# A change to a kernel

A Trainium2 kernel in raw Bass. Each change is traced through the code before it is run; then its result is given, and at the end why.

## The inputs

From the reference program:

~~~python
kernel_name = 'mk_decoder_postln_d1_seqx_r8_3b9038'
~~~

The reference program's inputs, by name, type and shape:

~~~text
x: float32 [4, 256, 256]
itok_BxS_13_99985: int32 [4, 256]
ctx_2048: float32 [4, 256, 256]
L0_attn_Wq: float32 [64, 256]
L0_attn_Wk: float32 [64, 256]
L0_attn_Wv: float32 [256, 256]
L0_attn_Wo: float32 [256, 256]
L0_ffn_Wr: float32 [256, 4]
L0_ffn_br: float32 [4]
L0_ffn_Wg: float32 [4, 256, 1024]
L0_ffn_Wu: float32 [4, 256, 1024]
L0_ffn_Wd: float32 [4, 1024, 256]
~~~

## The kernel

This version passes the check below. Parts that the changes do not touch are left out, as marked.

~~~python
from contextlib import ExitStack
import numpy as np
import concourse.bass as bass
from concourse import mybir
ALU = mybir.AluOpType
ACT = mybir.ActivationFunctionType
AX = mybir.AxisListType
F32 = mybir.dt.float32
F32R = mybir.dt.float32r
BF16 = mybir.dt.bfloat16
I32 = mybir.dt.int32
P = 128
D = 256
DK = D // P
BATCH, SEQ = 4, 256
TOKENS = BATCH * SEQ
CHUNKS = TOKENS // P
RANK = 64
E = 4
# ... lines 20 to 24 left out
T = (TOKENS + E * (P - 1)) // P
EPS = 1e-5
FAR = float(1 << 20)
LOG, TOK, ROW = D, D + E, 264
XL = D + E
QKW = DK * 2 * RANK
REGION = TOKENS
BLOCKS2 = E * (REGION // P) + 1
PIECE = 512
GU = DK * 2 * FQ
CHUNK = GU + (FQ // P) * D
SLOTS = 3
CW = E + D + E
EARLY = 3
# ... lines 39 to 46 stand in the diff
    scr1 = nc.dram_tensor("x1_sorted", (T * P, ROW), F32).ap()
    scr2 = nc.dram_tensor("x2_sorted", (BLOCKS2 * P, ROW), F32).ap()
    with ExitStack() as ctx:
        def sb(name, shape, dt=F32):
            return ctx.enter_context(nc.sbuf_tensor(name, shape, dt))
        def sem(name):
            return ctx.enter_context(nc.semaphore(name))
# ... lines 54 to 59 left out
        rows = sb("rows", [P, T, ROW])
        buf = sb("buf", [P, T, ROW])
# ... lines 62 to 65 left out
        br_all = sb("br_all", [P, E])
        logit = sb("logit", [P, T, E])
        nmr = sb("nmr", [P, 2])
        mv2 = sb("mv2", [P, T, 2])
        ve2 = sb("ve2", [P, T])
        nm2 = sb("nm2", [P, T])
        rstd2 = sb("rstd2", [P, T])
        nmr2 = sb("nmr2", [P, T])
        padrow = sb("padrow", [P, ROW])
        ident = sb("ident", [P, P])
        below = sb("below", [P, P], BF16)
        ones = sb("ones", [P, P], BF16)
# ... lines 78 to 82 left out
        begins = sb("begins", [P, E, CHUNKS])
# ... lines 84 to 88 left out
        prio = sb("prio", [P, E])
        mhalf = sb("mhalf", [P, T])
        idf = sb("idf", [P, CHUNKS])
        ge1 = sb("ge1", [P, E + 1, CHUNKS])
        m1 = sb("m1", [P, CHUNKS, E], BF16)
        m1cum = sb("m1cum", [P, CHUNKS + 1, E], BF16)
        pos1 = sb("pos1", [P, CHUNKS, E])
# ... lines 96 to 109 stand in the diff
        count3 = sb("count3", [P, 3, BLOCKS])
        slot_of = sb("slot_of", [P, BLOCKS])
        shift = sb("shift", [P, BLOCKS + 1])
        step_of = sb("step_of", [P, BLOCKS])
# ... lines 114 to 123 left out
        stats = sb("stats", [P, 2, 6])
        mv = sb("mv", [P, 2, 2, 2])
        rstd = sb("rstd", [P, 2, 2])
        lmax = sb("lmax", [P, T])
        lw = sb("lw", [P, T, E + 1])
        lwmax = sb("lwmax", [P, T])
# ... lines 130 to 151 left out
        CTXN, CTX = E * DK * D, E * DK * CW
        phase2 = w_hi[:, HALF + CTXN:HALF + CTXN + CTX + 4 * D].bitcast(F32)
        ctx_f = phase2[:, 0:CTX]
        ctx4 = ctx_f.rearrange("p (e k n) -> p e k n", e=E, k=DK)
# ... lines 156 to 158 left out
        def x2s(t, part):
            o = t * 2 * D + part * D
            return xr[:, o:o + D]
        bank = [ctx.enter_context(nc.psum_tensor(f"bank{i}", [P, 512], F32)) for i in range(8)]
# ... lines 163 to 169 stand in the diff
        d_aqk, d_avo, d_xT0, d_xT, d_x, d_ids, d_wr = (
            sem(n) for n in ("d_aqk", "d_avo", "d_xT0", "d_xT", "d_x", "d_ids", "d_wr"))
        d_init1, d_init2 = sem("d_init1"), sem("d_init2")
        d_chunk = [sem(f"d_chunk{i}") for i in range(SLOTS)]
        d_rows = [sem(f"d_rows{t}") for t in range(T)]
        d_scat1, d_scat2, d_out = [sem(f"d_scat1_{i}") for i in range(2)], [sem(f"d_scat2_{i}") for i in range(2)], sem("d_out")
        d_ctx = sem("d_ctx")
        consts = sem("consts")
        pad_ready = sem("pad_ready")
        wvo_done, wvo_copied = sem("wvo_done"), sem("wvo_copied")
        m1_ready, r1_done, route1 = sem("m1_ready"), sem("r1_done"), sem("route1")
        qk_done, z_done, s_done, t_done, o_done = (sem(n) for n in ("qk_done", "z_done", "s_done", "t_done", "o_done"))
        qk_copied, z_copied, exp_done, aT_copied = (sem(n) for n in ("qk_copied", "z_copied", "exp_done", "aT_copied"))
        negmax_ready, o_read = sem("negmax_ready"), sem("o_read")
        var_ready, rstd_ready, row_ready = sem("var_ready"), sem("rstd_ready"), sem("row_ready")
        split_hi, split_lo = sem("split_hi"), sem("split_lo")
        dve_step = sem("dve_step")
        x_done, xhi_done, xlo_done, g_done = (sem(n) for n in ("x_done", "xhi_done", "xlo_done", "g_done"))
        silu_done, h_done, ht_done, hhi_done, hlo_done = (
            sem(n) for n in ("silu_done", "h_done", "ht_done", "hhi_done", "hlo_done"))
        y_done, y_read = sem("y_done"), sem("y_read")
        d_ctxn = sem("d_ctxn")
        br_done, wrc_ready, m_done, router = (
            sem(n) for n in ("br_done", "wrc_ready", "m_done", "router"))
# ... lines 194 to 200 stand in the diff
        lexp_done, topw_ready = sem("lexp_done"), sem("topw_ready")
        out_ready = sem("out_ready")
        LN1, LN3 = 0, CHUNKS
        PIECES = CHUNK // PIECE
# ... lines 205 to 209 left out
                q, e = divmod(n, E)
                o = ((q % 2) * E + e) * CHUNK + i * PIECE
                got.append((stage[:, n % SLOTS, i * PIECE:(i + 1) * PIECE], w_hi[:, o:o + PIECE], w_lo[:, o:o + PIECE]))
            return got
# ... lines 214 to 227 stand in the diff
        def _(sp):
            xT_rows = xT_in.rearrange("p (k n) -> p k n", k=DK)
            def load_chunk(n):
                if n >= SLOTS:
                    sp.wait_ge(split_lo, pieces_to(n - SLOTS + 1))
                sp.dma_start(stage[:, n % SLOTS, :], wffn_in[n]).then_inc(d_chunk[n % SLOTS], 16)
            sp.dma_start(awt[:, 0:QKW], aw[:, 0:QKW]).then_inc(d_aqk, 16)
            sp.dma_start(xT[:, :, 0:SEQ], xT_rows[:, :, 0:SEQ]).then_inc(d_xT0, 16)
            sp.dma_start(awt[:, QKW:], aw[:, QKW:]).then_inc(d_avo, 16)
            sp.dma_start(xT[:, :, SEQ:], xT_rows[:, :, SEQ:]).then_inc(d_xT, 16)
# ... lines 238 to 250 stand in the diff
            for t in range(EARLY):
                sorted_rows(t)
# ... lines 253 to 258 stand in the diff
                return sp.value_load(row2[0:1, t:t + 1], min_val=0, max_val=(BLOCKS2 - 1) * P)
            def routed_row(t, r):
                sp.dma_start(rows[:, t, :], scr2[bass.ds(r, P), :]).then_inc(d_rows[t], 16)
            sp.wait_ge(row_table, 1)
            r = [first_row(t) for t in range(EARLY)]
            sp.wait_ge(d_scat2[0], 16 * ROUTED)
            for t in range(EARLY):
                routed_row(t, r[t])
            sp.wait_ge(row_table, 2)
            r = {t: first_row(t) for t in range(EARLY, EARLY + 2)}
            sp.wait_ge(d_scat2[1], 16 * (T - ROUTED))
            for t in range(EARLY, T):
# ... lines 271 to 275 left out
            sp.wait_ge(d_out, 16 * T)
        @block.gpsimd
        def _(pool):
            def const(ins):
                ins.then_inc(consts, 1)
                const.n += 1
# ... lines 282 to 288 left out
            const(g.memset(ones_f[:], 1.0))
            const(g.memset(ones32[:], 1.0))
            const(g.memset(shift[:, 0:1], 0.0))
            const(g.memset(mhalf[:], -0.5))
            const(g.memset(lw[:], 0.5))
            const(g.memset(buf[:, :, LOG:ROW], 0.0))
            const(g.iota(tile_no[:], pattern=[[1, T]], base=0, channel_multiplier=0,
                         allow_small_or_imprecise_dtypes=True))
            const(g.iota(tile_no1[:], pattern=[[1, T]], base=1, channel_multiplier=0,
                         allow_small_or_imprecise_dtypes=True))
            const(g.iota(begins[:], pattern=[[REGION, E], [P, CHUNKS]], base=0, channel_multiplier=0,
                         allow_small_or_imprecise_dtypes=True))
            const(g.iota(ends[:], pattern=[[REGION, E], [P, CHUNKS]], base=P, channel_multiplier=0,
                         allow_small_or_imprecise_dtypes=True))
            const(g.iota(expert_of[:].rearrange("p (e c) -> p e c", e=E), pattern=[[1, E], [0, CHUNKS]], base=0,
                         channel_multiplier=0, allow_small_or_imprecise_dtypes=True))
            const(g.iota(expert_from[:], pattern=[[CHUNKS, E - 1]], base=CHUNKS, channel_multiplier=0,
# ... lines 306 to 313 stand in the diff
                                  pattern=[[-1, P]], channel_multiplier=1))
            const(g.affine_select(out=below[:], in_=below[:], compare_op=ALU.is_gt, fill=0.0, base=0,
                                  pattern=[[1, P]], channel_multiplier=-1))
            const(g.iota(buf[:, 0:CHUNKS, TOK], pattern=[[P, CHUNKS]], base=0, channel_multiplier=1,
                         allow_small_or_imprecise_dtypes=True))
            assert const.n == CONSTS
            def split(k):
                _, _, src, hi, lo = all_pieces[k]
                pool.wait_ge(split_hi, k + 1)
                g.tensor_tensor(out=lo, in0=src, in1=hi.bitcast(F32), op=ALU.subtract).then_inc(split_lo, 1)
            def root(n, buf, i):
                pool.wait_ge(var_ready, n + 1)
                g.tensor_tensor(out=rstd[:, buf, i:i + 1], in0=mv[:, buf, i, 1:2], in1=mhalf[:, 0:1],
                                op=ALU.pow).then_inc(rstd_ready, 1)
            def scatter1(c):
                pool.wait_ge(row_ready, c + 1)
                g.indirect_dma_start(out=scr1, out_offset=bass.IndirectOffsetOnAxis(ap=slot1[:, c:c + 1], axis=0),
                                     in_=buf[:, c, :], in_offset=None, bounds_check=T * P - 1,
                                     oob_is_err=False).then_inc(d_scat1[c // (2 * SORTED)], 16)
            done = 0
            for _ in range(POOL_SPLITS[0]):
# ... lines 335 to 337 left out
            pool.wait_ge(d_init1, 16)
            for b in range(BATCH):
                for i in range(2):
                    root(LN1 + 2 * b + i, b % 2, i)
                for i in range(2):
                    scatter1(2 * b + i)
                for _ in range(POOL_SPLITS[b + 1]):
# ... lines 345 to 350 stand in the diff
                g.tensor_scalar(out=ve2[:, a:b], in0=mv2[:, a:b, 1], scalar1=EPS, scalar2=None,
                                op0=ALU.add).then_inc(pool_step, 1)
# ... lines 353 to 358 stand in the diff
                pool.wait_ge(nm2_ready, n + 1)
                g.tensor_tensor(out=nmr2[:, a:b], in0=nm2[:, a:b], in1=rstd2[:, a:b],
                                op=ALU.mult).then_inc(nmr2_ready, 1)
            def scatter2(t):
                pool.wait_ge(slot_ready, GROUP_OF[t] + 1)
                pool.wait_ge(x2_ready, t + 1)
# ... lines 365 to 383 stand in the diff
                    if q < NQ - 1:
                        for k in quarter_pieces(q + 1, t):
                            split(k)
            root(LN3, 0, 0)
            for t in range(T):
# ... lines 389 to 391 left out
                g.indirect_dma_start(out=out, out_offset=bass.IndirectOffsetOnAxis(ap=outidx[:, t:t + 1], axis=0),
                                     in_=buf[:, t, 0:D], in_offset=None, bounds_check=TOKENS - 1,
                                     oob_is_err=False).then_inc(d_out, 16)
        @block.tensor
        def _(pe):
            mm, tr = nc.tensor.matmul, nc.tensor.transpose
            def split_mm(dst, xhi, xlo, whi, wlo, start, stop):
# ... lines 399 to 404 stand in the diff
                for k in range(DK):
# ... lines 406 to 411 stand in the diff
            pe.wait_ge(d_avo, 16)
            for d in range(DK):
                for k in range(DK):
                    last = mm(pW[:, d * D:(d + 1) * D], wv[:, k, d * P:(d + 1) * P], woT[:, k, :],
                              start=k == 0, stop=k == DK - 1)
            last.then_inc(wvo_done, 1)
            pe.wait_ge(consts, CONSTS)
            pe.wait_ge(m1_ready, CHUNKS)
            R1 = pR1[:, 0:CHUNKS * E]
            mm(R1, below[:], m1[:].rearrange("p c e -> p (c e)"), start=True, stop=False)
            mm(R1, ones[:], m1cum[:, 0:CHUNKS, :].rearrange("p c e -> p (c e)"), start=False, stop=True)
            mm(pR1[:, 64:64 + E], ones[:], m1cum[:, CHUNKS, :], start=True, stop=True)
            mm(pR1[:, 72:72 + E], ones[:], m1cum[:, 2 * SORTED, :], start=True, stop=True).then_inc(r1_done, 1)
            pe.wait_ge(d_wr, 32)
            for k in range(DK):
                mm(pWrSum, ones_f[:], wr[:, k, :], start=k == 0, stop=k == DK - 1)
            mm(pBr, one_row[:], br[:], start=True, stop=True).then_inc(br_done, 1)
            def ctx_router():
# ... lines 430 to 432 left out
                for e in range(E):
                    for f in range(DK):
                        o = (e * DK + f) * E
                        for k in range(DK):
                            last = mm(pM[:, o:o + E], ctxn[:, e, k, f * P:(f + 1) * P], wrc[:, k, :],
                                      start=k == 0, stop=k == DK - 1)
                last.then_inc(m_done, 1)
            def z_of(b):
# ... lines 441 to 443 left out
                for i in range(2):
                    for k in range(DK):
                        o = b * SEQ + i * P
                        last = mm(pZ[:, i * D:(i + 1) * D], xT[:, k, o:o + P], wvo[:, k, :],
                                  start=k == 0, stop=k == DK - 1)
                last.then_inc(z_done, 1)
            def scores(b):
# ... lines 451 to 453 left out
                for i in range(2):
                    last = mm(pS[b % 2][:, i * SEQ:(i + 1) * SEQ], qk[:, b % 2, 0, i * P:(i + 1) * P],
                              qk[:, b % 2, 1, :], start=True, stop=True)
                last.then_inc(s_done, 1)
            def turn(b):
# ... lines 459 to 461 left out
                for j in range(2):
                    for i in range(2):
                        last = tr(pT[:, j * SEQ + i * P:j * SEQ + (i + 1) * P],
                                  at[:, b % 2, i, j * P:(j + 1) * P], ident[:])
                last.then_inc(t_done, 1)
            def mix(b):
# ... lines 468 to 470 left out
                for i in range(2):
                    if b >= 1:
                        pe.wait_ge(o_read, 2 * (b - 1) + i + 1)
                    for j in range(2):
                        last = mm(pO[i][:, 0:D], aT[:, b % 2, j, i * P:(i + 1) * P],
                                  zt[:, b % 2, j, :], start=j == 0, stop=j == 1)
                    last.then_inc(o_done, 1)
# ... lines 478 to 496 left out
            def tx(t):
                pe.wait_ge(d_rows[t], 16)
                if t >= 2:
                    pe.wait_ge(x1_copied, t - 1)
                for k in range(DK):
                    last = tr(pX[t % 2][:, k * P:(k + 1) * P], rows[:, t, k * P:(k + 1) * P], ident[:])
                last.then_inc(x_done, 1)
            def up(t):
                off = ctx_off(t)
# ... lines 506 to 508 left out
                for k in range(DK):
                    last = mm(pG[t % 2][:, 0:E + D], x1T[t % 2][:, k * P:(k + 1) * P], ctx_f[:, bass.ds(off + k * CW, E + D)],
                              start=k == 0, stop=k == DK - 1)
                last.then_inc(g_done, 1)
            def th(t):
                pe.wait_ge(h_done, t + 1)
                if t >= 1:
                    pe.wait_ge(h1_copied, t)
                for k in range(DK):
# ... lines 518 to 530 stand in the diff
                pe.wait_ge(mask_ready, n + 1)
# ... lines 532 to 538 stand in the diff
            pe.wait_ge(router, 2)
            pe.wait_ge(tables, 1)
# ... lines 541 to 546 stand in the diff
                    th(i - 1)
                    down(i - 2)
                    tx(i)
                    tx(i + 1)
                    up(i)
                else:
                    if i + 1 < T and i + 1 != EARLY:
# ... lines 554 to 569 stand in the diff
                    pe.wait_ge(xlo_done, t - 1)
                for k in range(DK):
                    last = tr(fX[t % 2][:, k * P:(k + 1) * P], rows[:, t, k * P:(k + 1) * P], ident[:])
                last.then_inc(x_done, 1)
# ... lines 574 to 577 left out
            def fup(j):
                q, t = items[j]
                off = w_off(j)
                if t == 0:
                    pe.wait_ge(split_lo, (q + 1) * Q_PIECES)
                if q == 0:
                    pe.wait_ge(xlo_done, t + 1)
                if j >= 2:
                    pe.wait_ge(h_done, T + j - 1)
                for k in range(DK):
                    w = bass.ds(off + ((q % 2) * E * CHUNK + k * 2 * FQ), 2 * FQ)
                    last = split_mm(fA[j % 2][:, :], x2s(t, 0)[:, k * P:(k + 1) * P], x2s(t, 1)[:, k * P:(k + 1) * P],
                                    w_hi[:, w], w_lo[:, w], k == 0, k == DK - 1)
                last.then_inc(g_done, 1)
            def fth(j):
# ... lines 593 to 595 left out
                for k in range(FQ // P):
                    last = tr(fH[j % 2][:, k * P:(k + 1) * P], hid[:, (T + j) % 2, k * P:(k + 1) * P], ident[:])
                last.then_inc(ht_done, 1)
            def fdown(j):
                q, t = items[j]
                pe.wait_ge(hlo_done, j + 1)
                if j >= 2:
                    pe.wait_ge(y_read, T + j - 1)
                b = j % 2
                off = offs.pop(j)
                for k in range(FQ // P):
                    w = bass.ds(off + ((q % 2) * E * CHUNK + GU + k * D), D)
                    last = split_mm(fY[j % 2][:, 0:D], hT[:, b, 0, k * P:(k + 1) * P], hT[:, b, 1, k * P:(k + 1) * P],
                                    w_hi[:, w], w_lo[:, w], k == 0, k == FQ // P - 1)
                last.then_inc(y_done, 1)
# ... lines 611 to 630 left out
        def _(act):
# ... lines 632 to 635 left out
            def copy_qk(b):
# ... lines 637 to 639 left out
                for w in range(2):
                    a(qk[:, b % 2, w, :], pQK[w * RANK:(w + 1) * RANK, 0:SEQ], ACT.Copy).then_inc(qk_copied, 1)
            def copy_z(b):
# ... lines 643 to 645 left out
                a(zt[:, b % 2, :, :].rearrange("p c d -> p (c d)"), pZ[:, :], ACT.Copy).then_inc(z_copied, 1)
# ... lines 647 to 653 left out
            def split(k):
                n, _, src, hi, _ = all_pieces[k]
                act.wait_ge(d_chunk[n % SLOTS], 16 * (n // SLOTS + 1))
                if n >= E:
                    act.wait_ge(y_done, T + (n // E - 1) * T)
                a(hi, src, ACT.Copy).then_inc(split_hi, 1)
            act.wait_ge(consts, CONSTS)
# ... lines 661 to 673 left out
            for b in range(BATCH):
# ... lines 675 to 677 left out
                a(aT[:, b % 2, :, :].rearrange("p j i -> p (j i)"), pT[:, :], ACT.Copy).then_inc(aT_copied, 1)
                if b + 1 < BATCH:
                    exps(b + 1)
                if b + 2 < BATCH:
                    copy_qk(b + 2)
# ... lines 683 to 692 stand in the diff
            a(ctx4[:, :, :, 0:E], wrc[:].unsqueeze(1).broadcast_to([P, E, DK, E]), ACT.Copy).then_inc(router, 1)
            act.wait_ge(m_done, 1)
            a(ctx4[:, :, :, E + D:CW], pM.rearrange("p (e k n) -> p e k n", e=E, k=DK), ACT.Copy).then_inc(router, 1)
            def x1copy(t):
# ... lines 697 to 699 left out
                a(x1T[t % 2], pX[t % 2][:, 0:D], ACT.Copy).then_inc(x1_copied, 1)
            def silu(t):
# ... lines 702 to 704 left out
                a(rows[:, t, LOG:LOG + E], pG[t % 2][:, 0:E], ACT.Copy)
                a(gate[:, t % 2, :], pG[t % 2][:, E:E + D], ACT.Silu).then_inc(silu_done, 1)
            def h1copy(t):
                act.wait_ge(ht_done, t + 1)
                if t >= 2:
# ... lines 710 to 719 stand in the diff
                    h1copy(i - 1)
                    x1copy(i)
                    x1copy(i + 1)
                    silu(i)
                else:
                    if i + 1 < T and i + 1 != EARLY:
                        x1copy(i + 1)
                    if i < T:
                        silu(i)
                    if 1 <= i:
# ... lines 730 to 737 stand in the diff
            def fsilu(j):
                act.wait_ge(g_done, T + j + 1)
                act.wait_ge(h_done, T + j - 1)
                a(gate[:, (T + j) % 2, :], fA[j % 2][:, 0:FQ], ACT.Silu).then_inc(silu_done, 1)
            def fhhi(j):
                act.wait_ge(ht_done, T + j + 1)
                act.wait_ge(y_done, T + j - 1)
                a(hT[:, j % 2, 0, :], fH[j % 2][:, 0:FQ], ACT.Copy).then_inc(hhi_done, 1)
            def norm_row(t):
                act.wait_ge(nmr_ready, t + 1)
                a(buf[:, t, 0:D], buf[:, t, 0:D], ACT.Identity, bias=nmr[:, t % 2:t % 2 + 1],
                  scale=rstd[:, t % 2, 0:1]).then_inc(out_ready, 1)
            fxhi(0)
            for i in range(len(items) + 4):
                if i == EARLY:
# ... lines 753 to 771 left out
                if i == T:
                    a(lexp[:], rows[:, :, LOG:LOG + E], ACT.Exp).then_inc(lexp_done, 1)
        @block.vector
        def _(dve):
            v = nc.vector
            steps = [0]
            def step(ins):
                steps[0] += 1
                ins.then_inc(dve_step, 1)
                dve.wait_ge(dve_step, steps[0])
            def per_block(counts):
                return counts.unsqueeze(2).broadcast_to([P, E, CHUNKS])
            def by_expert(row):
                return row.rearrange("p (e c) -> p e c", e=E)
# ... lines 786 to 788 left out
            def early_flags(counts):
                step(v.tensor_tensor(out=by_expert(whole[:]), in0=per_block(counts), in1=ends[:], op=ALU.is_ge))
                running(nth[:], whole[:])
# ... lines 792 to 816 left out
            def maxes(b):
                dve.wait_ge(s_done, b + 1)
                v.tensor_reduce(out=negmax[:, b % 2, :], in_=pS[b % 2][:, :].rearrange("p (i j) -> p i j", i=2),
                                axis=AX.X, op=ALU.max, negate=True).then_inc(negmax_ready, 1)
# ... lines 821 to 853 left out
            v.tensor_tensor(out=slot1[:], in0=key1[:], in1=moved[:], op=ALU.add).then_inc(route1, 1)
# ... lines 855 to 860 left out
            def row_moments(b, i):
                c = 2 * b + i
                row = buf[:, c, 0:D]
                dve.wait_ge(o_done, c + 1)
                v.scalar_tensor_tensor(out=row, in0=pO[i][:, 0:D], scalar=rinv[:, b % 2, i:i + 1],
                                       in1=row, op0=ALU.mult, op1=ALU.add).then_inc(o_read, 1)
# ... lines 867 to 870 left out
            def row_norm(b, i):
                dve.wait_ge(rstd_ready, LN1 + 2 * b + i + 1)
                row = buf[:, 2 * b + i, 0:D]
                v.scalar_tensor_tensor(out=row, in0=row, scalar=mv[:, b % 2, i, 0:1],
                                       in1=rstd[:, b % 2, i:i + 1].broadcast_to([P, D]),
                                       op0=ALU.subtract, op1=ALU.mult).then_inc(row_ready, 1)
# ... lines 877 to 885 left out
            def hidden(t):
                dve.wait_ge(silu_done, t + 1)
                if t >= 2:
                    dve.wait_ge(ht_done, t - 1)
# ... lines 890 to 898 stand in the diff
                if t in GROUP_ENDING:
                    last.then_inc(aggr2_ready, 1)
            def choose(n):
# ... lines 902 to 947 stand in the diff
                                     in1=tile_no[:, 0:w].unsqueeze(2).broadcast_to([P, w, BLOCKS]), op=ALU.is_le))
                step(v.tensor_reduce(out=block_no[:, a:b], in_=is_slot[:, a:b, :], axis=AX.X, op=ALU.add))
                v.scalar_tensor_tensor(out=row2[:, a:b], in0=block_no[:, a:b], scalar=float(P), in1=ones_f[:, 0:w],
                                       op0=ALU.mult, op1=ALU.mult).then_inc(row_table, 1)
                step(v.tensor_tensor(out=past[:, a:b, :], in0=block_no[:, a:b].unsqueeze(2).broadcast_to([P, w, E - 1]),
                                     in1=expert_from[:].unsqueeze(1).broadcast_to([P, w, E - 1]), op=ALU.is_ge))
                step(v.tensor_reduce(out=expert[:, a:b], in_=past[:, a:b, :], axis=AX.X, op=ALU.add))
                v.scalar_tensor_tensor(out=off2[:, a:b], in0=expert[:, a:b], scalar=float(CHUNK), in1=ones_f[:, 0:w],
# ... lines 956 to 999 stand in the diff
                v.tensor_tensor(out=hid[:, (T + j) % 2, :], in0=fA[j % 2][:, FQ:2 * FQ], in1=gate[:, (T + j) % 2, :],
                                op=ALU.mult).then_inc(h_done, 1)
            def fhlo(j):
                dve.wait_ge(hhi_done, j + 1)
                v.tensor_tensor(out=hT[:, j % 2, 1, :], in0=fH[j % 2][:, 0:FQ],
                                in1=hT[:, j % 2, 0, :].bitcast(F32), op=ALU.subtract).then_inc(hlo_done, 1)
            def fsum(j):
                q, t = items[j]
                dve.wait_ge(y_done, T + j + 1)
                if q == 0:
                    v.tensor_copy(acc[:, t, :], fY[j % 2][:, 0:D]).then_inc(y_read, 1)
                elif q < NQ - 1:
                    v.tensor_tensor(out=acc[:, t, :], in0=fY[j % 2][:, 0:D], in1=acc[:, t, :],
                                    op=ALU.add).then_inc(y_read, 1)
                if q == NQ - 2:
                    dve.wait_ge(y_read, T + j + 1)
                    step(v.scalar_tensor_tensor(out=acc[:, t, :], in0=acc[:, t, :], scalar=topw[:, t:t + 1],
                                                in1=rows[:, t, 0:D], op0=ALU.mult, op1=ALU.add))
            def gates():
                dve.wait_ge(lexp_done, 1)
                step(v.reduce_sum(lsum[:], lexp[:], AX.X))
                step(v.reciprocal(topw[:], lsum[:]))
                step(v.tensor_copy(outidx[:], rows[:, :, TOK]))
            def finish(t):
                dve.wait_ge(y_done, T + len(items) - T + t + 1)
                r = buf[:, t, 0:D]
                v.scalar_tensor_tensor(out=r, in0=fY[(len(items) - T + t) % 2][:, 0:D], scalar=topw[:, t:t + 1],
                                       in1=acc[:, t, :], op0=ALU.mult, op1=ALU.add).then_inc(y_read, 1)
                dve.wait_ge(y_read, len(items) + t + 1)
                step(v.bn_stats(stats[:, t % 2, :], r))
                step(v.bn_aggr(mv[:, t % 2, 0, :], stats[:, t % 2, :]))
                variance_eps(t % 2, 0).then_inc(var_ready, 1)
            def finish_norm(t):
                dve.wait_ge(rstd_ready, LN3 + t + 1)
                if t >= 2:
# ... lines 1035 to 1041 stand in the diff
                    fxlo(i)
# ... lines 1043 to 1049 stand in the diff
                    if 1 <= i <= len(items):
                        fhlo(i - 1)
                if 2 <= i <= len(items) + 1 - T:
                    fsum(i - 2)
# ... lines 1054 to 1095 left out
~~~

## The check

Each version is built for the chip and then run in the instruction-level simulator with its race detector on. The run must end, and the outputs must be finite and agree with the reference within bounds. A version can fail by a data race, a semaphore race, a deadlock, NaN or inf, wrong values, a read of memory that it has not written, or a refusal by the build. The simulator fills memory that was never written with NaN and refuses most reads of bytes that still belong to an earlier tile.

## Change 1, to the kernel above

~~~diff
--- before.py
+++ after.py
@@ -39,8 +39,10 @@
 LATE = T - EARLY
 SORTED = BATCH - 1
 ROUTED = 7
+WHOLE1 = -(-(TOKENS - E * (P - 1)) // P)
 BLOCKS = E * CHUNKS
-GROUPS = [(0, 4), (4, 7), (7, 9), (9, 11)]
+GROUPS = [(0, 3), (3, 5), (5, 7), (7, 9), (9, 11)]
+ADDED_BY_PE = (T - 2, T - 1)
 GROUP_OF = {t: n for n, (a, b) in enumerate(GROUPS) for t in range(a, b)}
 GROUP_ENDING = {b - 1: n for n, (a, b) in enumerate(GROUPS)}
 def route_kernel(nc, aw, xT_in, x_in, ids_in, wr_in, br_in, ctx_in, ctxn_in, wffn_in, out):
@@ -96,14 +98,13 @@
         key1 = sb("key1", [P, CHUNKS])
         moved = sb("moved", [P, CHUNKS])
         slot1 = sb("slot1", [P, CHUNKS], I32)
-        m2 = sb("m2", [P, T, E], BF16)
-        base8 = sb("base8", [P, T + 2, E], BF16)
+        m2 = sb("m2", [P, T, E + 1], BF16)
+        base8 = sb("base8", [P, T + 2, E + 1], BF16)
         prio2 = sb("prio2", [P, T, E])
-        pos2 = sb("pos2", [P, T, E])
-        slot2f = sb("slot2f", [P, T])
+        pos2 = sb("pos2", [P, T, E + 1])
         slot2 = sb("slot2", [P, T], I32)
         valid = sb("valid", [P, T])
-        far = sb("far", [P, T])
+        nrs2 = sb("nrs2", [P, T])
         whole = sb("whole", [P, BLOCKS])
         nth = sb("nth", [P, BLOCKS])
         flags = sb("flags", [P, 3, BLOCKS])
@@ -163,7 +164,7 @@
         pQK, pZ, pS, pT, pR1, pW = bank[0], bank[1], bank[2:4], bank[4], bank[6], bank[7]
         pO = [bank[5], bank[7]]
         pX, pG, pH, pY = [bank[0], bank[7]], [bank[1], bank[5]], bank[2], [bank[3], bank[4]]
-        pR = bank[6][:, 0:(T + 2) * E].rearrange("p (t e) -> p t e", e=E)
+        pR = bank[6][:, 0:(T + 2) * (E + 1)].rearrange("p (t e) -> p t e", e=E + 1)
         pWrSum, pBr, pM = bank[5][:, 0:E], bank[5][:, 8:8 + E], pR1[:, 160:160 + E * DK * E]
         fX = [bank[0], bank[7]]
         fA, fH, fY = [bank[1], bank[5]], [bank[2], bank[6]], [bank[3], bank[4]]
@@ -194,7 +195,8 @@
         aggr_ready, x1_copied, h1_copied = sem("aggr_ready"), sem("x1_copied"), sem("h1_copied")
         aggr2_ready, rstd2_ready, nmr2_ready, nm2_ready = (
             sem(n) for n in ("aggr2_ready", "rstd2_ready", "nmr2_ready", "nm2_ready"))
-        pool_step, lw_half = sem("pool_step"), sem("lw_half")
+        pool_step, valid_step, valid_ready = sem("pool_step"), sem("valid_step"), sem("valid_ready")
+        nrs_ready, shift2_ready = sem("nrs_ready"), sem("shift2_ready")
         x2_ready, nmr_ready = sem("x2_ready"), sem("nmr_ready")
         mask_ready, r_done, slot_ready = (sem(n) for n in ("mask_ready", "r_done", "slot_ready"))
         tables, row_table = sem("tables"), sem("row_table")
@@ -214,14 +216,14 @@
         all_pieces = [(n, i) + p for n in range(NQ * E) for i, p in enumerate(piece_list(n))]
         Q_PIECES = E * PIECES
         ACT_SPLITS = [2, 1, 3, 2, 2, 2]
-        POOL_SPLITS = [4, 1, 1, 1, 5]
+        POOL_SPLITS = [4, 0, 0, 0, 8]
         assert sum(ACT_SPLITS) == sum(POOL_SPLITS) == Q_PIECES
         share = [0, 1, 1, 2, 1, 2, 1, 2, 1, 1, 0]
         assert sum(share) == Q_PIECES and len(share) == T
         def quarter_pieces(q, t):
             a = q * Q_PIECES + sum(share[:t])
             return range(a, a + share[t])
-        CONSTS = 22
+        CONSTS = 23
         items = [(q, t) for q in range(NQ) for t in range(T)]
         block = ctx.enter_context(nc.Block())
         @block.sync
@@ -238,13 +240,16 @@
             load_chunk(0)
             sp.dma_start(buf[:, 0:CHUNKS, 0:D], x_in.rearrange("p (c d) -> p c d", c=CHUNKS)).then_inc(d_x, 16)
             sp.wait_ge(pad_ready, 1)
-            sp.dma_start(scr1.rearrange("(p r) c -> p r c", p=P),
-                         padrow[:].unsqueeze(1).broadcast_to([P, T, ROW])).then_inc(d_init1, 16)
+            sp.dma_start(scr1[WHOLE1 * P:T * P, :].rearrange("(p r) c -> p r c", p=P),
+                         padrow[:].unsqueeze(1).broadcast_to([P, T - WHOLE1, ROW])).then_inc(d_init1, 16)
             load_chunk(1)
             sp.dma_start(ctxn, ctxn_in.rearrange("p (e k f) -> p e k f", e=E, k=DK)).then_inc(d_ctxn, 16)
             load_chunk(2)
             sp.dma_start(ctx4[:, :, :, E:E + D], ctx_in.rearrange("p (e k d) -> p e k d", e=E, k=DK)).then_inc(d_ctx, 16)
             load_chunk(3)
+            pads2 = scr2.rearrange("(p r) c -> p r c", p=P)
+            HALF2 = BLOCKS2 // 2
+            sp.dma_start(pads2[:, 0:HALF2, :], padrow[:].unsqueeze(1).broadcast_to([P, HALF2, ROW])).then_inc(d_init2, 16)
             def sorted_rows(t):
                 sp.dma_start(rows[:, t, :], scr1[t * P:(t + 1) * P, :]).then_inc(d_rows[t], 16)
             sp.wait_ge(d_scat1[0], 16 * 2 * SORTED)
@@ -253,6 +258,8 @@
             sp.wait_ge(d_scat1[1], 16 * (CHUNKS - 2 * SORTED))
             for t in range(EARLY, T):
                 sorted_rows(t)
+            sp.dma_start(pads2[:, HALF2:BLOCKS2, :],
+                         padrow[:].unsqueeze(1).broadcast_to([P, BLOCKS2 - HALF2, ROW])).then_inc(d_init2, 16)
             for n in range(E, E + SLOTS):
                 load_chunk(n)
             def first_row(t):
@@ -306,8 +313,9 @@
                          allow_small_or_imprecise_dtypes=True))
             const(g.iota(prio[:], pattern=[[-1, E]], base=E, channel_multiplier=0,
                          allow_small_or_imprecise_dtypes=True))
-            const(g.iota(base8[:], pattern=[[0, T + 2], [REGION // P, E]], base=0, channel_multiplier=0,
+            const(g.iota(base8[:, :, 0:E], pattern=[[0, T + 2], [REGION // P, E]], base=0, channel_multiplier=0,
                          allow_small_or_imprecise_dtypes=True))
+            const(g.memset(base8[:, :, E:E + 1], FAR / P))
             pool.wait_ge(consts, const.n)
             g.memset(padrow[:, TOK:TOK + 1], FAR).then_inc(pad_ready, 1)
             const(g.affine_select(out=ident[:], in_=ident[:], compare_op=ALU.is_equal, fill=0.0, base=0,
@@ -345,6 +353,15 @@
                     split(done)
                     done += 1
             assert done == Q_PIECES
+            def validity():
+                for t in range(T):
+                    pool.wait_ge(d_rows[t], 16)
+                g.tensor_copy(buf[:, :, TOK], rows[:, :, TOK]).then_inc(valid_step, 1)
+                g.tensor_scalar(out=valid[:], in0=rows[:, :, TOK], scalar1=float(TOKENS), scalar2=None,
+                                op0=ALU.is_lt).then_inc(valid_step, 1)
+                pool.wait_ge(valid_step, 2)
+                g.tensor_tensor(out=prio2[:], in0=prio[:].unsqueeze(1).broadcast_to([P, T, E]),
+                                in1=valid[:].unsqueeze(2).broadcast_to([P, T, E]), op=ALU.mult).then_inc(valid_ready, 1)
             def root2(n):
                 a, b = GROUPS[n]
                 pool.wait_ge(aggr2_ready, n + 1)
@@ -353,6 +370,8 @@
                 pool.wait_ge(pool_step, n + 1)
                 g.tensor_tensor(out=rstd2[:, a:b], in0=ve2[:, a:b], in1=mhalf[:, a:b],
                                 op=ALU.pow).then_inc(rstd2_ready, 1)
+                if b > ROUTED:
+                    return
                 g.tensor_scalar(out=nm2[:, a:b], in0=mv2[:, a:b, 0], scalar1=-1.0, scalar2=None,
                                 op0=ALU.mult).then_inc(nm2_ready, 1)
                 pool.wait_ge(rstd2_ready, n + 1)
@@ -365,19 +384,18 @@
                 g.indirect_dma_start(out=scr2, out_offset=bass.IndirectOffsetOnAxis(ap=slot2[:, t:t + 1], axis=0),
                                      in_=buf[:, t, :], in_offset=None, bounds_check=E * REGION - 1,
                                      oob_is_err=False).then_inc(d_scat2[t // ROUTED], 16)
-            pool.wait_ge(d_init2, 16)
+            validity()
             root2(0)
-            for t in range(3):
-                scatter2(t)
             root2(1)
-            for t in range(3, 6):
+            pool.wait_ge(d_init2, 32)
+            for t in range(0, 3):
                 scatter2(t)
             root2(2)
-            scatter2(6)
-            for t in range(7, 9):
+            for t in range(3, ROUTED):
                 scatter2(t)
             root2(3)
-            for t in range(9, T):
+            root2(4)
+            for t in range(ROUTED, T):
                 scatter2(t)
             for q in range(NQ):
                 for t in range(T):
@@ -399,6 +417,10 @@
                 mm(dst, xhi, whi, start=start, stop=False)
                 mm(dst, xhi, wlo, start=False, stop=False)
                 return mm(dst, xlo, whi, start=False, stop=stop)
+            idle_rhs = ones[:].unsqueeze(1).broadcast_to([P, 4, P])
+            def idle_products(n):
+                for _ in range(n):
+                    mm(bank[2][:, :].rearrange("p (a b) -> p a b", a=4), ones[:], idle_rhs, start=True, stop=True)
             def qk_of(b):
                 if b >= 1:
                     pe.wait_ge(qk_copied, 2 * b)
@@ -406,6 +428,8 @@
                     last = mm(pQK[:, 0:SEQ], wqk[:, k, :], xT[:, k, b * SEQ:(b + 1) * SEQ],
                               start=k == 0, stop=k == DK - 1)
                 last.then_inc(qk_done, 1)
+            pe.wait_ge(consts, CONSTS)
+            idle_products(2)
             pe.wait_ge(d_aqk, 16)
             pe.wait_ge(d_xT0, 16)
             qk_of(0)
@@ -518,13 +542,17 @@
                     last = tr(pH[:, k * P:(k + 1) * P], hid[:, t % 2, k * P:(k + 1) * P], ident[:])
                 last.then_inc(ht_done, 1)
             def down(t):
-                pe.wait_ge(h1_copied, t + 1)
                 if t >= 2:
                     pe.wait_ge(y_read, t - 1)
+                if t in ADDED_BY_PE:
+                    pe.wait_ge(silu_done, t + 1)
+                    mm(pY[t % 2][:, 0:D + E], ident[:], rows[:, t, 0:XL], start=True, stop=False)
+                pe.wait_ge(h1_copied, t + 1)
                 off = offs.pop(t)
                 for k in range(DK):
                     last = mm(pY[t % 2][:, 0:D + E], h1T[t % 2][:, k * P:(k + 1) * P],
-                              ctx_f[:, bass.ds(off + (k * CW + E), D + E)], start=k == 0, stop=k == DK - 1)
+                              ctx_f[:, bass.ds(off + (k * CW + E), D + E)],
+                              start=k == 0 and t not in ADDED_BY_PE, stop=k == DK - 1)
                 last.then_inc(y_done, 1)
             def rank(n):
                 a, b = GROUPS[n]
@@ -532,7 +560,7 @@
                 mm(pR[:, a:b, :], below[:], m2[:, a:b, :], start=False, stop=False, skip_group_check=True)
                 for s in range(a, b):
                     end = T + 2 if s < ROUTED else T + 1
-                    last = mm(pR[:, s + 1:end, :], ones[:], m2[:, s:s + 1, :].broadcast_to([P, end - s - 1, E]),
+                    last = mm(pR[:, s + 1:end, :], ones[:], m2[:, s:s + 1, :].broadcast_to([P, end - s - 1, E + 1]),
                               start=False, stop=s == T - 1, skip_group_check=True)
                 last.then_inc(r_done, 1)
             pe.wait_ge(d_ctx, 16)
@@ -541,6 +569,7 @@
             pe.wait_ge(route1, 1)
             mm(pR[:, :, :], ones[:], base8[:], start=True, stop=False, skip_group_check=True)
             pe.wait_ge(o_read, CHUNKS)
+            idle_products(4)
             tx(0)
             for i in range(T + 2):
                 if i == EARLY:
@@ -554,16 +583,20 @@
                         tx(i + 1)
                     if i < T:
                         up(i)
-                    if i == 7:
-                        rank(0)
                     if 1 <= i <= T:
                         th(i - 1)
                     if i == 10:
-                        rank(1)
+                        rank(2)
                     if 2 <= i:
                         down(i - 2)
-            rank(2)
+                    if i == 6:
+                        rank(0)
+                    if i == 8:
+                        rank(1)
+            idle_products(10)
             rank(3)
+            idle_products(4)
+            rank(4)
             def ftx(t):
                 pe.wait_ge(d_rows[t], 32)
                 if t >= 2:
@@ -683,10 +716,6 @@
                 splits(ACT_SPLITS[2 + b])
                 if b + 2 < BATCH:
                     copy_z(b + 2)
-                if b == 0:
-                    act.wait_ge(pad_ready, 1)
-                    act.dma_start(scr2.rearrange("(p r) c -> p r c", p=P),
-                                  padrow[:].unsqueeze(1).broadcast_to([P, BLOCKS2, ROW])).then_inc(d_init2, 16)
             assert done[0] == Q_PIECES
             a(gate[:, 0, 0:1], ones_f[:, 0:1], ACT.Silu)
             act.wait_ge(wrc_ready, 1)
@@ -710,10 +739,23 @@
                     act.wait_ge(y_done, t - 1)
                 a(h1T[t % 2], pH[:, 0:D], ACT.Copy).then_inc(h1_copied, 1)
             def norm2(t):
-                act.wait_ge(nmr2_ready, GROUP_OF[t] + 1)
+                if t < ROUTED:
+                    act.wait_ge(nmr2_ready, GROUP_OF[t] + 1)
+                else:
+                    act.wait_ge(shift2_ready, t - ROUTED + 1)
                 a(buf[:, t, 0:D], buf[:, t, 0:D], ACT.Identity, bias=nmr2[:, t:t + 1],
                   scale=rstd2[:, t:t + 1]).then_inc(x2_ready, 1)
-            NORMS_AT = {6: (0,), 7: (1, 2), 8: (3,), 9: (4, 5), 10: (6,)}
+            def shift2(n):
+                s, e = GROUPS[n]
+                act.wait_ge(rstd2_ready, n + 1)
+                a(nrs2[:, s:e], rstd2[:, s:e], ACT.Copy, scale=-1.0).then_inc(nrs_ready, 1)
+                act.wait_ge(nrs_ready, n - GROUP_OF[ROUTED] + 1)
+                for t in range(s, e):
+                    a(nmr2[:, t:t + 1], mv2[:, t, 0:1], ACT.Identity, scale=nrs2[:, t:t + 1]).then_inc(shift2_ready, 1)
+            def evict(t):
+                act.wait_ge(y_done, t + 1)
+                a(buf[:, t, 0:XL], pY[t % 2][:, 0:XL], ACT.Copy).then_inc(y_read, 1)
+            NORMS_AT = {6: (0, 1), 7: (2,), 8: (3, 4), 10: (5, 6)}
             x1copy(0)
             for i in range(T + 1):
                 if i == EARLY:
@@ -730,8 +772,12 @@
                         h1copy(i - 1)
                 for t in NORMS_AT.get(i, ()):
                     norm2(t)
-            for t in range(ROUTED, T):
-                norm2(t)
+            for t in ADDED_BY_PE:
+                evict(t)
+            for n in range(GROUP_OF[ROUTED], len(GROUPS)):
+                shift2(n)
+                for t in range(*GROUPS[n]):
+                    norm2(t)
             def fxhi(t):
                 act.wait_ge(x_done, T + t + 1)
                 a(x2s(t, 0), fX[t % 2][:, 0:D], ACT.Copy).then_inc(xhi_done, 1)
@@ -890,9 +936,10 @@
                 v.tensor_tensor(out=hid[:, t % 2, :], in0=pG[t % 2][:, E:E + D], in1=gate[:, t % 2, :],
                                 op=ALU.mult).then_inc(h_done, 1)
             def residual(t):
-                dve.wait_ge(y_done, t + 1)
-                v.tensor_tensor(out=buf[:, t, 0:XL], in0=pY[t % 2][:, 0:XL], in1=rows[:, t, 0:XL],
-                                op=ALU.add).then_inc(y_read, 1)
+                if t not in ADDED_BY_PE:
+                    dve.wait_ge(y_done, t + 1)
+                    v.tensor_tensor(out=buf[:, t, 0:XL], in0=pY[t % 2][:, 0:XL], in1=rows[:, t, 0:XL],
+                                    op=ALU.add).then_inc(y_read, 1)
                 dve.wait_ge(y_read, t + 1)
                 step(v.bn_stats(stats[:, t % 2, :], buf[:, t, 0:D]))
                 last = v.bn_aggr(mv2[:, t, :], stats[:, t % 2, :])
@@ -902,46 +949,28 @@
                 a, b = GROUPS[n]
                 w = b - a
                 lm = buf[:, a:b, LOG:LOG + E]
+                if n == 0:
+                    dve.wait_ge(valid_ready, 1)
                 dve.wait_ge(rstd2_ready, n + 1)
-                if w == 1:
-                    step(v.scalar_tensor_tensor(out=logit[:, a, :], in0=buf[:, a, LOG:LOG + E], scalar=rstd2[:, a:b],
-                                                in1=br_all[:], op0=ALU.mult, op1=ALU.add))
-                    step(v.tensor_reduce(out=lmax[:, a:b], in_=logit[:, a:b, :], axis=AX.X, op=ALU.max))
-                    step(v.scalar_tensor_tensor(out=lw[:, a, 0:E], in0=logit[:, a, :], scalar=lmax[:, a:b],
-                                                in1=prio2[:, a, :], op0=ALU.is_ge, op1=ALU.mult))
-                else:
-                    step(v.tensor_tensor(out=logit[:, a:b, :], in0=lm,
-                                         in1=rstd2[:, a:b].unsqueeze(2).broadcast_to([P, w, E]), op=ALU.mult))
-                    step(v.tensor_tensor(out=logit[:, a:b, :], in0=logit[:, a:b, :],
-                                         in1=br_all[:].unsqueeze(1).broadcast_to([P, w, E]), op=ALU.add))
-                    step(v.tensor_reduce(out=lmax[:, a:b], in_=logit[:, a:b, :], axis=AX.X, op=ALU.max))
-                    step(v.tensor_tensor(out=lw[:, a:b, 0:E], in0=logit[:, a:b, :],
-                                         in1=lmax[:, a:b].unsqueeze(2).broadcast_to([P, w, E]), op=ALU.is_ge))
-                    step(v.tensor_tensor(out=lw[:, a:b, 0:E], in0=lw[:, a:b, 0:E], in1=prio2[:, a:b, :], op=ALU.mult))
+                step(v.tensor_tensor(out=logit[:, a:b, :], in0=lm,
+                                     in1=rstd2[:, a:b].unsqueeze(2).broadcast_to([P, w, E]), op=ALU.mult))
+                step(v.tensor_tensor(out=logit[:, a:b, :], in0=logit[:, a:b, :],
+                                     in1=br_all[:].unsqueeze(1).broadcast_to([P, w, E]), op=ALU.add))
+                step(v.tensor_reduce(out=lmax[:, a:b], in_=logit[:, a:b, :], axis=AX.X, op=ALU.max))
+                step(v.tensor_tensor(out=lm, in0=logit[:, a:b, :],
+                                     in1=lmax[:, a:b].unsqueeze(2).broadcast_to([P, w, E]), op=ALU.subtract))
+                step(v.scalar_tensor_tensor(out=lw[:, a:b, 0:E], in0=lm, scalar=0.0, in1=prio2[:, a:b, :],
+                                            op0=ALU.is_ge, op1=ALU.mult))
                 step(v.tensor_reduce(out=lwmax[:, a:b], in_=lw[:, a:b, :], axis=AX.X, op=ALU.max))
-                v.tensor_tensor(out=m2[:, a:b, :], in0=lw[:, a:b, 0:E],
-                                in1=lwmax[:, a:b].unsqueeze(2).broadcast_to([P, w, E]),
+                v.tensor_tensor(out=m2[:, a:b, :], in0=lw[:, a:b, :],
+                                in1=lwmax[:, a:b].unsqueeze(2).broadcast_to([P, w, E + 1]),
                                 op=ALU.is_equal).then_inc(mask_ready, 1)
-                v.tensor_tensor(out=lm, in0=logit[:, a:b, :],
-                                in1=lmax[:, a:b].unsqueeze(2).broadcast_to([P, w, E]), op=ALU.subtract)
             def place(n):
                 a, b = GROUPS[n]
                 dve.wait_ge(mask_ready, n + 1)
                 dve.wait_ge(r_done, n + 1)
                 step(v.tensor_tensor(out=pos2[:, a:b, :], in0=pR[:, a:b, :], in1=m2[:, a:b, :], op=ALU.mult))
-                step(v.tensor_reduce(out=slot2f[:, a:b], in_=pos2[:, a:b, :], axis=AX.X, op=ALU.add))
-                v.tensor_tensor(out=slot2[:, a:b], in0=slot2f[:, a:b], in1=far[:, a:b],
-                                op=ALU.add).then_inc(slot_ready, 1)
-            def validity(a, b):
-                for t in range(a, b):
-                    dve.wait_ge(d_rows[t], 16)
-                v.tensor_copy(buf[:, a:b, TOK], rows[:, a:b, TOK])
-                step(v.tensor_scalar(out=valid[:, a:b], in0=rows[:, a:b, TOK], scalar1=float(TOKENS), scalar2=None,
-                                     op0=ALU.is_lt))
-                step(v.tensor_scalar(out=far[:, a:b], in0=valid[:, a:b], scalar1=-FAR, scalar2=FAR, op0=ALU.mult,
-                                     op1=ALU.add))
-                step(v.tensor_tensor(out=prio2[:, a:b, :], in0=prio[:].unsqueeze(1).broadcast_to([P, b - a, E]),
-                                     in1=valid[:, a:b].unsqueeze(2).broadcast_to([P, b - a, E]), op=ALU.mult))
+                v.tensor_reduce(out=slot2[:, a:b], in_=pos2[:, a:b, :], axis=AX.X, op=ALU.add).then_inc(slot_ready, 1)
             def row_tables(a, b):
                 w = b - a
                 step(v.tensor_tensor(out=is_slot[:, a:b, :], in0=nth[:].unsqueeze(1).broadcast_to([P, w, BLOCKS]),
@@ -956,44 +985,45 @@
                                        op0=ALU.mult, op1=ALU.mult).then_inc(tables, 1)
             def early_tables():
                 dve.wait_ge(r_done, GROUP_OF[ROUTED - 1] + 1)
-                early_flags(pR[:, T + 1, :])
+                early_flags(pR[:, T + 1, 0:E])
                 row_tables(0, EARLY)
                 early_chosen()
             def late_tables():
-                step(v.tensor_tensor(out=by_expert(whole[:]), in0=per_block(pR[:, T, :]), in1=begins[:], op=ALU.is_gt))
+                step(v.tensor_tensor(out=by_expert(whole[:]), in0=per_block(pR[:, T, 0:E]), in1=begins[:], op=ALU.is_gt))
                 step(v.tensor_tensor(out=whole[:], in0=whole[:], in1=flags[:, 0, :], op=ALU.subtract))
                 running(nth[:], whole[:])
                 row_tables(EARLY, T)
+            def fxlo(t):
+                dve.wait_ge(xhi_done, t + 1)
+                v.tensor_tensor(out=x2s(t, 1), in0=fX[t % 2][:, 0:D], in1=x2s(t, 0).bitcast(F32),
+                                op=ALU.subtract).then_inc(xlo_done, 1)
             for i in range(T):
                 if i == EARLY:
                     residual(i - 2)
                 hidden(i)
-                if i == 2:
-                    validity(0, EARLY)
-                if i == 6:
+                if i == 5:
                     choose(0)
-                if i == 9:
-                    choose(1)
-                if i == 10:
-                    place(1)
-                if i >= 2 and i != EARLY:
-                    residual(i - 2)
-                if i == EARLY + 2:
-                    validity(EARLY, T)
                 if i == 7:
                     place(0)
+                    choose(1)
+                if i == 9:
+                    place(1)
+                    choose(2)
+                if i == 10:
+                    place(2)
+                    residual(i - 3)
+                if i >= 2 and i != EARLY and i != 9:
+                    residual(i - 2)
+            early_tables()
             residual(9)
-            early_tables()
-            choose(2)
             residual(10)
-            place(2)
             choose(3)
             place(3)
+            choose(4)
+            place(4)
+            fxlo(0)
+            fxlo(1)
             late_tables()
-            def fxlo(t):
-                dve.wait_ge(xhi_done, t + 1)
-                v.tensor_tensor(out=x2s(t, 1), in0=fX[t % 2][:, 0:D], in1=x2s(t, 0).bitcast(F32),
-                                op=ALU.subtract).then_inc(xlo_done, 1)
             def fhidden(j):
                 dve.wait_ge(silu_done, T + j + 1)
                 dve.wait_ge(ht_done, T + j - 1)
@@ -1035,7 +1065,6 @@
                     dve.wait_ge(out_ready, t - 1)
                 v.scalar_tensor_tensor(out=nmr[:, t % 2:t % 2 + 1], in0=mv[:, t % 2, 0, 0:1], scalar=-1.0,
                                        in1=rstd[:, t % 2, 0:1], op0=ALU.mult, op1=ALU.mult).then_inc(nmr_ready, 1)
-            fxlo(0)
             for i in range(len(items) + 3):
                 if i == EARLY:
                     fhlo(i - 1)
@@ -1043,7 +1072,7 @@
                     fxlo(i + 1)
                     fhidden(i)
                 else:
-                    if i + 1 < T and i + 1 != EARLY:
+                    if 1 <= i and i + 1 < T and i + 1 != EARLY:
                         fxlo(i + 1)
                     if i < len(items):
                         fhidden(i)
~~~

### Trace

1. The diff, in order.
 - Constants: `WHOLE1`, five `GROUPS` with ends 3, 5, 7, 9, 11, and `ADDED_BY_PE = (9, 10)` (T = 1532//128 = 11).
 - `m2`, `base8`, `pos2` gain a fifth column; `slot2f` and `far` go; `nrs2` comes.
 - `pR` grows to 13*5 = 65 columns of bank 6.
 - New semaphores `valid_step`, `valid_ready`, `nrs_ready`, `shift2_ready`; `lw_half` goes.
 - `POOL_SPLITS` is redistributed; `CONSTS` becomes 23.
 - SP: `scr1` padded from row 640; `scr2` padded in two DMAs on `d_init2`.
 - Pool: `base8` memset, `validity()`, shorter `root2`, scatter order.
 - PE: `idle_products` on bank 2, identity product in `down`, ranks moved.
 - ACT: the `scr2` fill removed; `shift2` and `evict` added, `evict` incrementing `y_read`.
 - DVE: `residual`, `choose`, `place`, loop order, `fxlo` moved.

2. Is part of `scr1` left unwritten? `WHOLE1` = ceil(516/128) = 5. Four experts leave at most 4*127 rows in partial blocks, so at least 516 rows, hence 5 blocks, are whole. The rest is rows 640 to 1408, 768 = 128*6, which matches `T - WHOLE1`. That whole blocks come first rests on `slot1`, whose lines are left out; `EARLY = 3` and the three `flags` classes are consistent with it. No fault shows.

3. `scr2` fill: 16 and 17 of 33 rows per partition, both after `pad_ready`. Pool waits `d_init2, 32`, the full sum of both DMAs, so no partial count can meet it. SP issues the second after `sorted_rows`, which needs only `d_scat1`, so no cycle. Closed.

4. Column E: `base8` holds 8192, exact in bf16, and 128 partitions sum to 2^20. `lw` column E keeps 0.5 from its memset. A valid row has priority at least 1, so column E of `m2` is 0; an invalid row has zeros and selects column E. Its slot is at least 2^20, beyond `bounds_check` 4095, and is dropped. `tensor_reduce` writes I32 from fp32 sums, a 4-byte output; the Trainium skill does not say this is refused. `CONSTS`: one new memset, 22 + 1 = 23.

5. Column 64 of bank 6 held first-routing counts. The base product waits `route1`, issued after the slot computation, and `start=True` on that bank was already ordered there. One group opens the bank and later products add to it, which fits the Trainium skill's PSUM page on `has_written` bits. Closed on the printed lines.

6. `idle_products` writes all of bank 2. At the start nothing has used it. After `o_read, CHUNKS`, scores of batch 2 have passed through exp, turn and mix. After the loop, `down(10)` has waited `h1_copied` 11, so ACT has read `pH`. No reader is live.

7. Deadlock check around the moved ranks. `choose(0)` at DVE i=5 needs `residual(2)`, run at i=4. PE `rank(0)` ends trip 6, after `down(4)`, which needs `y_read` 3. `place(0)` at DVE i=7 needs that rank. `choose(1)` at 7 needs `residual(4)` from i=6; `rank(1)` at PE 8; `place(1)` at DVE 9. `choose(2)` at 9 needs `residual(6)` from i=8; `rank(2)` at PE 10; `place(2)` at DVE 10. Pool runs `root2(2)` after scattering 0 to 2, which need group 0 and `norm2(2)` at ACT trip 7. No cycle.

8. `validity()` on Pool waits all eleven `d_rows`, writes TOK and `valid`, waits `valid_step, 2`, then signals `valid_ready`. `choose(0)` waits it, and the routed rows come only after the scatters. The old iota values in TOK were read by `scatter1` before `d_rows`. Ordered.

9. Identity product: `ident` and `rows[:, t, 0:260]` are fp32 and 260 columns fit one bank. `silu_done, t + 1` covers the logits written into `rows` before the Silu on ACT's FIFO. Then `start=False` adds to it. Values are right.

10. Who increments `y_read`? `residual(0..8)` on DVE gives one each; `evict(9)` and `evict(10)` on ACT give one each, then the final phase. The waits before the final phase are `pe.wait_ge(y_read, t - 1)` in `down` and `dve.wait_ge(y_read, t + 1)` in `residual`. Are the two engines' increments ordered?
 - `residual(8)` should bring the value from 8 to 9. `evict(9)` should bring it to 10.
 - `evict(9)` waits only `y_done` 10, from `down(9)`. `down(9)` waits `y_read` 8, from `residual(7)`, plus `silu_done` 10 and `h1_copied` 10.

11. Does anything else put `residual(8)` first? On ACT, the trips before `evict(9)` include `norm2(5)` and `norm2(6)`, which need group 2 and so `residual(6)`; and `h1copy(10)`, which waits `ht_done` 11 and `y_done` 9. `ht_done` 11 follows `th(10)`, which follows `hidden(10)`. DVE trip 10 is `hidden(10)`, `place(2)`, `residual(7)`, `residual(8)`. Hence `hidden(10)` and the increment of `residual(7)` precede `evict(9)`, but nothing requires `residual(8)` to.

12. Consequence at value 8: DVE runs bn_stats and bn_aggr of row 7, then the add of row 8, while PE runs `down(9)` and ACT `evict(9)`. If ACT increments first, the value is 9.
 - `down(10)`, waiting `y_read` 9, may write `pY[0]` (bank 3) with the identity product while `residual(8)` still reads `pY[0]`.
 - `dve.wait_ge(y_read, 9)` inside `residual(8)` may also pass on ACT's increment before its own add has landed, so bn_stats reads old `buf` data.
 The wait for 9 can be met by two different increments.

13. Remaining places. `nm2_ready` reaches 3 for groups ending by 7, `shift2` uses `nrs_ready` 1 and 2 and `shift2_ready` 1 to 4; these agree. `fxlo(0)` and `fxlo(1)` before `late_tables` need early routed rows only, already tabled by `early_tables`.

14. Forecast: the `y_read` wait for 9, shared by DVE and ACT increments without an order between them, is the first fault expected. The bank 3 hazard follows from the same missing order and ranks behind it. Measured timing might keep the values right, but the detector judges order.

Verdict before the run: it fails with a semaphore race (chance of passing: 12 in 100).

### Result

The version was refused by the build.

~~~text
ValueError: Not accumulating in float32! This might be a precision bug. Fix or silence `with nc.allow_low_precision(reason=...):`
  line 1122, in kernel: route_kernel(nc, *args, out)
  line 820, in route_kernel: @block.vector
  line 1007, in _: place(0)
  line 973, in place: v.tensor_reduce(out=slot2[:, a:b], in_=pos2[:, a:b, :], axis=AX.X, op=ALU.add).then_inc(slot_ready, 1)
~~~

## Trying a fix

The message names the `v.tensor_reduce(out=slot2[:, a:b], in_=pos2[:, a:b, :], ...)` in `place`, first reached from `place(0)`. It refuses an adding reduction whose output is not float32, and `slot2` is `I32`. Step 4 judged the values exact and let this through. Before the change the reduction wrote the fp32 `slot2f`, and a separate `tensor_tensor` add with `far` wrote `slot2`. The change dropped both tensors and reduced straight into the integers. A repair must sum into fp32 and convert in a second instruction, which carries `slot_ready`. `lmax[:, a:b]` can hold the sum: its last printed reader in `choose(n)` is stepped, and `place(n)` follows on DVE, so no tensor is added. The other printed adding reductions, into `block_no` and `expert`, stood in the passing version.

~~~diff
--- before.py
+++ after.py
@@ -971,5 +971,6 @@
                 dve.wait_ge(r_done, n + 1)
                 step(v.tensor_tensor(out=pos2[:, a:b, :], in0=pR[:, a:b, :], in1=m2[:, a:b, :], op=ALU.mult))
-                v.tensor_reduce(out=slot2[:, a:b], in_=pos2[:, a:b, :], axis=AX.X, op=ALU.add).then_inc(slot_ready, 1)
+                step(v.tensor_reduce(out=lmax[:, a:b], in_=pos2[:, a:b, :], axis=AX.X, op=ALU.add))
+                v.tensor_copy(slot2[:, a:b], lmax[:, a:b]).then_inc(slot_ready, 1)
             def row_tables(a, b):
                 w = b - a
~~~

The sum is now fp32, and `step` orders it before the copy, which still gives one `slot_ready` per group. The integers, near 2^20 at most, convert exactly. The build should get past `place`. The fault it hid is likely to show next: the wait `y_read` 9 can be met by ACT's `evict(9)` before `residual(8)`, as steps 10 to 12 find. That weighs heavily against a pass. Chance of passing: 13 in 100.

The patched version failed with a semaphore race.

~~~text
SemaphoreRace: Activation (I-4186) increments semaphore 163:y_read from 9 to 10 and is not ordered after DVE (I-4961)'s wait for it >= 9, which can be met by DVE (I-4959) (incremented it to 9) and also by this update: on hardware the wait may pass after either.
~~~

### A second try, on top of the first

The first fault is gone: the build passed `place`, and the fault that it hid now shows, the one steps 10 to 12 of the trace found. Activation's update from 9 to 10 is the increment of `evict(9)`. DVE's wait for 9 is `dve.wait_ge(y_read, t + 1)` in `residual(8)`, whose own add, the other DVE instruction named, made the value 9. The change moved the increments of rows 9 and 10 to ACT, where `evict(9)` waits only `y_done` 10. That needs `residual(7)`, not `residual(8)`. A repair can order each `evict(t)` after the first `t` increments. A wait for `y_read` at `t` does so for both rows, and covers the wait for 9 in `down(10)` too; a wait on PE before `down(9)` would also hold back its matmuls.

~~~diff
--- before.py
+++ after.py
@@ -754,4 +754,5 @@
                     a(nmr2[:, t:t + 1], mv2[:, t, 0:1], ACT.Identity, scale=nrs2[:, t:t + 1]).then_inc(shift2_ready, 1)
             def evict(t):
+                act.wait_ge(y_read, t)
                 act.wait_ge(y_done, t + 1)
                 a(buf[:, t, 0:XL], pY[t % 2][:, 0:XL], ACT.Copy).then_inc(y_read, 1)
~~~

`evict(9)` now follows all nine DVE increments that the wait for 9 counts, and `evict(10)` follows `evict(9)`. The new wait closes no cycle in the printed lines: `residual(8)` needs `down(8)`, `hidden(10)` and `place(2)`, all fed by ACT work that stands before `evict(9)`. After 11 only DVE increments `y_read`, behind its own wait for 11. What remains is another fault behind this one, in the moved ranks, `fxlo` or the left-out lines. Chance of passing: 69 in 100.

The patched version passed the check.

The patched version was not run on a chip. The first patch cures the refusal, at the cost of one more instruction in `place`. The first try said that a repair must sum into fp32 and convert in a second instruction. That is too strict: the message also offers to silence the refusal with `nc.allow_low_precision(reason=...)`, which was not tried here. The second cures the race and gives up the freedom of `evict(9)` to run before `residual(8)`; a semaphore of ACT's own, with each wait told which one to count, could keep it. Beside `block_no` and `expert`, `v.reduce_sum(lsum[:], lexp[:], AX.X)` is a third printed adding reduction, also in the passing version.

## Why change 1 failed

The build decides the first fault: it refuses an adding reduction whose output is not float32, however exact its values, unless `nc.allow_low_precision` silences the refusal. The fp32 `slot2f` kept these lines legal before the change, since a plain `tensor_tensor` add made the integers. The Trainium skill's Vector engine page gives fp32 compute, exact for integers below 2^24.

The second fault has its own rule. An increment that a wait for at least a count did not count, but that can also meet it, must be ordered after that wait, or after the increments it counted. Before the change DVE alone gave the residual phase's increments, in its own order.

On a chip. The build refuses this version, so no program exists and nothing reaches a chip.

The trace in hindsight. Step 4 went wrong. It reached the exact line, noted that "`tensor_reduce` writes I32 from fp32 sums", and closed it on element size. The printed declaration of `slot2` as I32, beside the removed F32 `slot2f`, showed an add reduction leaving float32, and the check names a refusal by the build among the ways to fail. Such a refusal comes before any race can be seen, so step 14 named the wrong first fault.

Steps 10 to 12 hold: once the build passed, the race on the wait for 9 was the next result. With `evict` ordered behind the earlier increments, the patched version passed, so no further fault of the change showed in the check.

To carry over. When a change folds a float32 reduction and a later conversion into one `tensor_reduce` with add, check the declared dtype of the new output: the builder refuses a target that is not float32, such as I32, however exact the sum. Sum into float32 and convert in a second instruction, or, where the values are shown to be exact, silence the refusal as the message offers. When a change moves some increments of a semaphore to another engine, order each one after the waits it must not meet, or after the increments that those waits count.
